# A change to a kernel

A Trainium2 kernel in raw Bass. Each change is traced through the code before it is run; then its result is given, and at the end why.

## The inputs

The reference program's inputs, by name, type and shape:

~~~text
x: float32 [32, 56, 128]
ctx_1024: float32 [32, 1500, 128]
mask_BxSxS2_if1: int32 [32, 56, 1500]
g_xattn: float32 [2]
g_ffn: float32 [2]
L0_xattn_qw: float32 [128, 128]
L0_xattn_qb: float32 [128]
L0_xattn_kw: float32 [128, 128]
L0_xattn_kb: float32 [128]
L0_xattn_vw: float32 [128, 128]
L0_xattn_vb: float32 [128]
L0_xattn_ow: float32 [128, 128]
L0_xattn_ob: float32 [128]
L0_ffn_w_ln1: float32 [128]
L0_ffn_Wq: float32 [128, 1024]
L0_ffn_Wkva: float32 [128, 48]
L0_ffn_Wkvb: float32 [16, 512]
L0_ffn_Wo: float32 [1024, 128]
L0_ffn_w_ln2: float32 [128]
L0_ffn_Wgate: float32 [128, 8]
L0_ffn_expert_bias: float32 [8]
L0_ffn_Wg: float32 [8, 128, 64]
L0_ffn_Wu: float32 [8, 128, 64]
L0_ffn_Wd: float32 [8, 64, 128]
L0_ffn_sWg: float32 [1, 128, 64]
L0_ffn_sWu: float32 [1, 128, 64]
L0_ffn_sWd: float32 [1, 64, 128]
L1_xattn_Wq: float32 [128, 128]
L1_xattn_bq: float32 [128]
L1_xattn_Wk: float32 [128, 128]
L1_xattn_bk: float32 [128]
L1_xattn_Wv: float32 [128, 128]
L1_xattn_bv: float32 [128]
L1_xattn_Wo: float32 [128, 128]
L1_xattn_bo: float32 [128]
L1_ffn_Wr: float32 [128, 8]
L1_ffn_W1: float32 [8, 128, 512]
L1_ffn_b1: float32 [8, 512]
L1_ffn_W2: float32 [8, 512, 128]
L1_ffn_b2: float32 [8, 128]
~~~

## The kernel

This version passes the check below. Parts that the changes do not touch are left out, as marked.

~~~python
from contextlib import ExitStack
import numpy as np
import concourse.bass as bass
from concourse import mybir
F32 = mybir.dt.float32
I32 = mybir.dt.int32
U32 = mybir.dt.uint32
BF16 = mybir.dt.bfloat16
ALU = mybir.AluOpType
ACT = mybir.ActivationFunctionType
AX = mybir.AxisListType
C = 128
# ... lines 13 to 16 left out
PAIRS = H // 2
ROWS = 2 * T
# ... lines 19 to 23 left out
SB = 3
SW = KEYS // SB
# ... lines 26 to 41 left out
E = 8
I0 = 64
# ... lines 44 to 50 left out
    def sem(name):
        mine.append(nc.alloc_semaphore(ph + name))
        return mine[-1]
# ... lines 54 to 62 left out
def load_next(block, nxt):
    @block.sync
    def _(sp):
        for dst, src in nxt["loads"]:
            sp.dma_start(dst[tuple(slice(None) for _ in dst.shape)], src).then_inc(nxt["w_dma"], 16)
def norm_phase(nc, res, src_gate, want_rms, ph, nxt):
    XT, XN, UPD = res["XT"], res["XN"], res["UPD"]
    tokens = res["tokens"]
    W, N = chunks_of(tokens)
    with ExitStack() as ctx:
        sem = phase_semaphores(nc, ctx, ph)
        sb = lambda n, s: ctx.enter_context(nc.sbuf_tensor(ph + n, s, F32))
        assert N <= 4
        NT, PER = tokens // ROWS, W // ROWS
# ... lines 77 to 95 left out
        block = ctx.enter_context(nc.Block())
        load_next(block, nxt)
        def cols(n):
            return slice(n * W, n * W + W)
        @block.gpsimd
        def _(pool):
            pool.memset(ones[:, :], 1.0).then_inc(ones_ready, 1)
        @block.tensor
        def _(pe):
            def squares_mean(rnd):
                for n in range(N):
                    pe.wait_ge(sq_ready, rnd * N + n + 1)
                    for t in range(PER):
                        mm = pe.matmul(var_ps[0:ROWS, n * PER + t:n * PER + t + 1], sq[:, n, t * ROWS:(t + 1) * ROWS], res["avg"][:, 0:1], start=True, stop=True)
                mm.then_inc(var_done, 1)
            def widen(rnd):
                for n in range(N):
                    pe.wait_ge(diag_ready, rnd * N + n + 1)
                    pe.matmul(mean_ps[:, n, 0:W], ones[:, :], diag[:, n, :, :].rearrange("r t q -> r (t q)"), start=True, stop=True).then_inc(wide_done, 1)
            for n in range(N):
                if src_gate is not None:
                    pe.wait_ge(x_ready, n + 1)
                pe.matmul(mean_ps[:, n, 0:W], res["avg"][:, :], XT[:, cols(n)], start=True, stop=True).then_inc(mean_done, 1)
            squares_mean(0)
            pe.wait_ge(ones_ready, 1)
            widen(0)
            if want_rms is not None:
                squares_mean(1)
                widen(1)
        @block.scalar
        def _(act):
            for n in range(N):
                act.wait_ge(dev_ready, n + 1)
                act.activation(sq[:, n, :], dev[:, n, :], ACT.Square).then_inc(sq_ready, 1)
            act.wait_ge(var_done, 1)
            act.activation(sd[:, :], var_ps[0:ROWS, 0:NT], ACT.Sqrt, bias=res["eps"][0:ROWS, 0:1]).then_inc(sd_ready, 1)
            if want_rms is not None:
                for n in range(N):
                    act.wait_ge(xn_ready, n + 1)
                    act.activation(sq[:, n, :], XN[:, cols(n)], ACT.Square).then_inc(sq_ready, 1)
                act.wait_ge(var_done, 2)
                act.activation(sd[:, :], var_ps[0:ROWS, 0:NT], ACT.Sqrt, bias=res["eps"][0:ROWS, 0:1]).then_inc(sd_ready, 1)
        @block.vector
        def _(dve):
# ... lines 140 to 144 left out
                    dve.tensor_tensor(diag[:, n, :, :], res["ident"][0:ROWS, 0:ROWS].unsqueeze(1).to_broadcast([ROWS, PER, ROWS]),
                                      sd[:, n * PER:(n + 1) * PER].unsqueeze(2).to_broadcast([ROWS, PER, ROWS]), ALU.mult).then_inc(diag_ready, 1)
# ... lines 147 to 164 left out
def load_phase(nc, res, ins, ph):
    with ExitStack() as ctx:
        sem = phase_semaphores(nc, ctx, ph)
# ... lines 168 to 170 left out
        block = ctx.enter_context(nc.Block())
# ... lines 172 to 174 left out
        def _(sp):
            for dst, src in todo:
                sp.dma_start(dst[:, :], src).then_inc(loaded, 16)
            sp.dma_start(qsel32[:, :, :], ins["qsel"]).then_inc(loaded, 16)
            sp.dma_start(res["gather"][:, :, :, :], ins["gather"]).then_inc(loaded, 16)
            sp.wait_ge(loaded, 16 * (len(todo) + 2))
        @block.vector
        def _(dve):
            dve.memset(res["avg"][:, :], 1.0 / C).then_inc(made, 1)
            dve.memset(res["eps"][:, :], EPS).then_inc(made, 1)
            dve.wait_ge(loaded, 16 * (len(todo) + 2))
            dve.tensor_copy(res["qsel"][:, :, :], qsel32[:, :, :]).then_inc(made, 1)
            dve.tensor_copy(res["identb"][:, :], res["ident"][:, :]).then_inc(made, 1)
        @block.scalar
        def _(act):
            act.wait_ge(loaded, 16 * (len(todo) + 2))
            act.activation(res["gates"][:, :], res["gates"][:, :], ACT.Tanh).then_inc(made, 1)
# ... lines 192 to 194 left out
def xattn_phase(nc, res, w, now, mask, ph):
    XN, UPD, B = res["XN"], res["UPD"], res["B"]
    tokens = res["tokens"]
    masked = mask is not None
    W, N = chunks_of(tokens)
    HALF = PAIRS // 2
    THIRDS = PAIRS * SB
    with ExitStack() as ctx:
        sem = phase_semaphores(nc, ctx, ph)
        sb = lambda n, s, d=F32: ctx.enter_context(nc.sbuf_tensor(ph + n, s, d))
        pb = lambda n, s: ctx.enter_context(nc.psum_tensor(ph + n, s, F32))
# ... lines 206 to 256 left out
        krest_ready = sem("krest_ready")
# ... lines 258 to 270 left out
        mT_ready = sem("mT_ready")
# ... lines 272 to 281 left out
        out_taken = sem("out_taken")
# ... lines 283 to 292 left out
        block = ctx.enter_context(nc.Block())
# ... lines 294 to 315 left out
        def _(sp):
# ... lines 317 to 342 left out
            sp.wait_ge(k2_ready, SB)
# ... lines 344 to 348 left out
            def batch(i, s, first, last):
                b = 2 * i + s
                final_pair = isinstance(i, int) and i == B // 2 - 1
                if not last:
                    sp.wait_ge(k2_ready, SB * (b + 2))
# ... lines 354 to 364 left out
        def _(pool):
# ... lines 366 to 374 left out
            def split_keys(b, s):
                for u in range(SB):
                    cols = slice(u * SW, (u + 1) * SW)
                    pool.wait_ge(krest_ready, SB * b + u + 1)
                    pool.tensor_tensor(kpart[:, s, 1, cols], krest[:, u, :], zero[:, 0:1].to_broadcast([C, SW]), ALU.add).then_inc(k1_ready, 1)
                    pool.wait_ge(k1_ready, SB * b + u + 1)
                    pool.tensor_tensor(kpart[:, s, 2, cols], krest[:, u, :], kpart[:, s, 1, cols], ALU.subtract).then_inc(k2_ready, 1)
            def make_mask(i, s, early_one):
# ... lines 383 to 386 left out
                pool.tensor_scalar(maskb[:, s, :].bitcast(F32), maskb[:, s, :], 0.0, MASKED, ALU.is_equal, ALU.mult).then_inc(mask_ready, 1)
            def make_pen0(b):
# ... lines 389 to 392 left out
                pool.tensor_scalar(pen0[:, :, :], maskT[:, :, :], 0.0, MASKED, ALU.is_equal, ALU.mult).then_inc(pen0_ready, 1)
            def make_pen(b, s, free):
# ... lines 395 to 397 left out
                pool.tensor_tensor(pen[:, s, :, :], pen0[:, :, :], live[:, :].unsqueeze(1).to_broadcast([C, KCH, T]), ALU.mult).then_inc(pen_ready, 1)
# ... lines 399 to 417 left out
        def _(pe):
            def keys(s, u):
                pe.matmul(m0_ps[:, 0:SW], wk[:, :], ctxT[:, s, u * SW:(u + 1) * SW], start=True, stop=True).then_inc(k_done, 1)
            def values(s, u):
                for jj in range(VJ):
                    j = u * VJ + jj
                    m = keys_of(j)
                    mm = pe.matmul(m1_ps[0:m, jj * C:(jj + 1) * C], ctxT[:, s, j * KC:j * KC + m], wv[:, :], start=True, stop=True)
                mm.then_inc(v_done, 1)
            def sum_penalties(b):
                pe.wait_ge(pen0_ready, b + 1)
                for j in range(KCH):
                    mm = pe.matmul(m0_ps[:, 0:T], ones[:, 0:C], pen0[:, j, :], start=(j == 0), stop=(j == KCH - 1))
                mm.then_inc(live_done, 1)
            def place_queries(b):
# ... lines 433 to 436 left out
                for p in range(PAIRS):
                    x = qlive[:, p // 2, :] if masked else qstack[:, p // 2, b * T:(b + 1) * T]
                    mm = pe.matmul(m1_ps[:, p * T:(p + 1) * T], res["qsel"][:, p % 2, :], x, start=True, stop=True)
                mm.then_inc(qpack_done, 1)
            def turn_maxima(b, g):
                bank = (m0_ps, m1_ps)[g]
                pe.wait_ge(mpart_ready, 2 * b + g + 1)
                for tt in range(HALF):
                    for r in (0, QW):
                        mm = pe.matmul(bank[r:r + 2, tt * T:(tt + 1) * T], mpart[:, g * HALF + tt, :], res["identb"][:, r:r + T], start=True, stop=True)
                mm.then_inc(mT_done, 1)
            def row_scores(i, s, t, k, first):
                b = 2 * i + s
                m = THIRDS * b + SB * t + k
                if t == 0 and k == 0:
                    pe.wait_ge(qpack_ready, 2 * b + 2)
                if b == 1 and t == 0 and k == 0:
                    pe.wait_ge(ones_dma, 64)
                if t % HALF == 0 and k == 0:
                    pe.wait_ge(kpack_dma[s][t // HALF], 16 * SLOTS * (i + 1))
                if not (first and t == 0 and k < 2):
                    pe.wait_ge(s_taken, m - 1)
                pe.matmul(row_ps[:, (SB * t + k) % 2, 0:SW], qpack[:, s, t, :, :].rearrange("x h q -> x (h q)"),
                          kpack[:, s, t, k * SW:(k + 1) * SW], start=True, stop=True).then_inc(s_done, 1)
            def key_scores(b, s, t, banks, first):
                n = PAIRS * b + t
                if t % HALF == 0 and banks[0] == 0:
                    pe.wait_ge(mT_ready, 4 * b + 2 * (t // HALF) + 2)
                    if masked and t == 0:
# ... lines 466 to 468 left out
                for k in banks:
                    whole = [j for j in range(k * TB, (k + 1) * TB) if keys_of(j) == KC]
                    for group in ([j for j in range(k * TB, (k + 1) * TB) if keys_of(j) < KC], whole):
# ... lines 472 to 474 left out
                        if masked:
                            pe.matmul(sT_ps[0:m, k, c0:c0 + len(group) * ROWS].rearrange("x (j h q) -> x j h q", h=2, q=T), res["identb"][:, 0:m],
                                      pen[:, s, j0:j0 + len(group), :].unsqueeze(2).to_broadcast([C, len(group), 2, T]), start=True, stop=False)
                        for j in group:
                            c = (j - k * TB) * ROWS
                            mm = pe.matmul(sT_ps[0:m, k, c:c + ROWS].rearrange("x (h q) -> x h q", q=T), kpack[:, s, t, j * KC:j * KC + m], qpack[:, s, t, :, 0:T],
                                           start=not masked, stop=(not masked or j == group[-1]))
                mm.then_inc(t_done, 1)
            def weigh(b, s, t, first):
                n = PAIRS * b + t
                pe.wait_ge(p_ready, 2 * n + 2)
                if t == 0:
                    pe.wait_ge(v_ready, SB * (b + 1))
                    if not first:
                        pe.wait_ge(pv_taken, 2 * b)
                if t == HALF:
                    pe.wait_ge(pv_taken, 2 * b + 1)
                for j in range(KCH):
                    g = j % 4
                    m = keys_of(j)
                    mm = pe.matmul(pv_ps[32 * g:32 * g + 32, (t % HALF) * ROWS:(t % HALF + 1) * ROWS], vx[0:m, s, j, t, :], pT[0:m, t % 2, j * ROWS:(j + 1) * ROWS], start=(j < 4), stop=(j >= KCH - 4))
                mm.then_inc(pv_done, 1)
# ... lines 497 to 507 left out
            def batch(i, s, first, last):
                b = 2 * i + s
                for t in range(PAIRS):
                    row_scores(i, s, t, 0, first)
                    if t == 0 and not last:
                        if not first:
                            pe.wait_ge(ctx_dma[1 - s], 16 * (i + s))
                        if b:
                            pe.wait_ge(mT_ready, 4 * b - 2)
                        keys(1 - s, 0)
                    if t == 1 and not last:
                        pe.wait_ge(krest_ready, SB * (b + 1) + 1)
                        keys(1 - s, 1)
                    if t == 2 and not last:
                        pe.wait_ge(krest_ready, SB * (b + 1) + 2)
                        keys(1 - s, 2)
                    if t == 3:
                        pe.wait_ge(v_ready, SB * b + 1)
                        values(s, 1)
                    if t == 4:
                        pe.wait_ge(v_ready, SB * b + 2)
                        values(s, 2)
                    if t == 5 and not last:
                        pe.wait_ge(v_ready, SB * b + 3)
                        place_queries(b + 1)
                    if t >= 5:
                        key_scores(b, s, t - 5, (0, 1), first)
                    elif not first:
                        key_scores(b - 1, 1 - s, t + PAIRS - 5, (0, 1), False)
                    row_scores(i, s, t, 1, first)
                    if t >= 5:
                        key_scores(b, s, t - 5, (2,), first)
                    elif not first:
                        key_scores(b - 1, 1 - s, t + PAIRS - 5, (2,), False)
                    if t == 6 and not first:
                        if last:
                            pe.wait_ge(v_ready, SB * b + 3)
# ... lines 545 to 566 stand in the diff
                        elif masked:
                            pe.wait_ge(qlive_ready, b + 2)
# ... lines 569 to 574 stand in the diff
            for n in range(N):
                pe.matmul(query_bank(n), wq[:, :], XN[:, n * W:(n + 1) * W], start=True, stop=True).then_inc(q_done, 1)
            for u in range(SB):
                if u:
                    pe.wait_ge(krest_ready, u)
                keys(0, u)
            pe.wait_ge(q2_ready, N)
            pe.wait_ge(set_up, SETUPS)
            for bank in (sT_ps[:, 0, :], sT_ps[:, 1, :], sT_ps[:, 2, :], m1_ps[:, :]):
                pe.matmul(bank, qpack[:, 0, 0, :, :].rearrange("x h q -> x (h q)"), ones[:, 0:512], start=True, stop=True)
            pe.wait_ge(krest_ready, SB)
            if masked:
                sum_penalties(0)
            place_queries(0)
            pe.wait_ge(ones_dma, 32)
            every_batch(batch)
            b = B - 1
            for t in range(6):
                if t == 0:
                    pe.wait_ge(out_taken, b)
                    turn_maxima(b, 1)
                if t < 5:
                    key_scores(b, 1, t + PAIRS - 5, (0, 1), False)
                    key_scores(b, 1, t + PAIRS - 5, (2,), False)
                weigh(b, 1, t + PAIRS - 6, False)
            pe.wait_ge(mT_ready, 4 * b + 4)
            select(b)
            project(b)
        @block.scalar
        def _(act):
# ... lines 605 to 612 left out
            def take_keys(b, s, u, packed):
                act.wait_ge(k_done, SB * b + u + 1)
# ... lines 615 to 618 left out
            def load_context(b, s):
                act.wait_ge(v_done, SB * (b - 1))
                act.dma_start(ctxT[:, s, :], w["ctxT"][bass.ds(b, 1), :, :].rearrange("a c k -> (a c) k")).then_inc(ctx_dma[s], 16)
            def take_values(b, s, u):
                act.wait_ge(v_done, SB * b + u + 1)
                act.activation(vx[:, s, u * VJ:(u + 1) * VJ, :, 0:2 * DH], m1_ps[:, :].rearrange("k (j p d) -> k j p d", p=PAIRS, d=2 * DH), ACT.Copy).then_inc(v_ready, 1)
            def take_queries(b, s):
                act.wait_ge(qpack_done, b + 1)
                for hh in range(2):
                    r = slice(hh * QW, hh * QW + QW)
                    act.activation(qpack[r, s, :, hh, 0:T], m1_ps[r, 0:PAIRS * T].rearrange("x (p q) -> x p q", q=T), ACT.Copy).then_inc(qpack_ready, 1)
            def take_maxima(b, s, g):
                bank = (m0_ps, m1_ps)[g]
                act.wait_ge(mT_done, 2 * b + g + 1)
                for hh in range(2):
                    r = slice(hh * QW, hh * QW + 2)
                    act.activation(qpack[r, s, g * HALF:(g + 1) * HALF, hh, 0:T], bank[r, 0:HALF * T].rearrange("x (p q) -> x p q", q=T), ACT.Copy).then_inc(mT_ready, 1)
            def take_pv(b, half):
                act.wait_ge(pv_done, PAIRS * b + HALF * (half + 1))
                act.activation(pv_sb[:, half, :], pv_ps[:, 0:HALF * ROWS], ACT.Copy).then_inc(pv_taken, 1)
# ... lines 639 to 641 left out
            def take_out(b):
                act.wait_ge(out_done, b + 1)
                act.activation(UPD[:, bass.ds(b * T, T)], m1_ps[:, 0:T], ACT.Identity, bias=bias[:, 2:3]).then_inc(out_taken, 1)
            def batch(i, s, first, last):
                b = 2 * i + s
                for t in range(PAIRS):
                    if t < SB and not last:
# ... lines 649 to 651 left out
                    if t == 5 and not last:
# ... lines 653 to 655 left out
                    elif not first:
# ... lines 657 to 674 left out
            for n in range(N):
                cols = slice(n * W, (n + 1) * W)
                act.wait_ge(q32_ready, n + 1)
                act.activation(qpart[:, 0, cols], q32[:, cols], ACT.Copy).then_inc(q0_ready, 1)
            for u in range(SB):
                take_keys(0, 0, u, None)
            for n in range(N):
                cols = slice(n * W, (n + 1) * W)
                act.wait_ge(qrest_ready, n + 1)
                act.activation(qpart[:, 1, cols], q32[:, cols], ACT.Copy).then_inc(q1_ready, 1)
# ... lines 685 to 698 left out
        def _(dve):
            def take_scores(b, s, t, k):
# ... lines 701 to 704 left out
                if masked:
# ... lines 706 to 708 left out
                    dve.tensor_tensor_reduce(scratch[:, turn, :], bank, maskb[:, s, k * SW:(k + 1) * SW].bitcast(F32), 1.0, -3.0e38, ALU.add, ALU.max, mxp[:, t, k:k + 1]).then_inc(s_taken, 1)
                else:
                    dve.tensor_reduce(mxp[:, t, k:k + 1], bank, AX.X, ALU.max).then_inc(s_taken, 1)
            def split_maxima(b, g):
                cols = slice(g * HALF, (g + 1) * HALF)
                n = 2 * b + g + 1
                dve.wait_ge(s_taken, THIRDS * b + SB * HALF * (g + 1))
                if masked:
                    dve.tensor_reduce(nmax0[:, :], mxp[:, cols, :], AX.X, ALU.max, negate=True).then_inc(nmax0_ready, 1)
                    dve.wait_ge(nmax0_ready, n)
                    dve.scalar_tensor_tensor(nmax[:, :], nmax0[:, :], -MASKED / 2, nmax0[:, :], ALU.is_lt, ALU.mult).then_inc(nmax_step, 1)
                else:
                    dve.tensor_reduce(nmax[:, :], mxp[:, cols, :], AX.X, ALU.max, negate=True).then_inc(nmax_step, 1)
                dve.wait_ge(nmax_step, n)
                dve.tensor_copy(mpart[:, cols, 0], nmax[:, :]).then_inc(mcast_ready, 1)
                dve.wait_ge(mcast_ready, n)
                dve.tensor_tensor(mpart[:, cols, 1], nmax[:, :], mpart[:, cols, 0], ALU.subtract).then_inc(mpart_ready, 1)
            def rest_of_keys(b, s, u):
                dve.wait_ge(k0_ready, SB * b + u + 1)
                if not (isinstance(b, int) and b == 0):
                    dve.wait_ge(k2_ready, SB * (b - 1) + u + 1)
                dve.scalar_tensor_tensor(krest[:, u, :], m0_ps[:, 0:SW], bias[:, 1:2], kpart[:, s, 0, u * SW:(u + 1) * SW], ALU.add, ALU.subtract).then_inc(krest_ready, 1)
            def find_live(b):
# ... lines 732 to 735 left out
                dve.scalar_tensor_tensor(qlive[:, :, :], m0_ps[0:3 * PAIR_ROWS, 0:T].unsqueeze(1).to_broadcast([3 * PAIR_ROWS, GROUPS, T]), MASKED * (KEYS - 0.5), qstack[:, :, bass.ds(b * T, T)], ALU.is_gt, ALU.mult).then_inc(qlive_ready, 1)
            def normalise(b):
# ... lines 738 to 740 left out
                dve.tensor_tensor(o_nrm[:, :], m1_ps[:, 0:ROWS], rrec[:, :], ALU.mult).then_inc(onrm_ready, 1)
            def join_heads(b):
                dve.wait_ge(oTa_ready, b + 1)
                dve.scalar_tensor_tensor(oT[:, :], o_nrm[:, T:ROWS], res["headsel"][:, 1:2], oTa[:, :], ALU.mult, ALU.add).then_inc(oT_ready, 1)
            def batch(i, s, first, last):
                b = 2 * i + s
                for t in range(PAIRS):
                    for k in range(SB):
# ... lines 749 to 751 left out
                        if k == 1 and t < SB and not last:
# ... lines 753 to 757 left out
                    if t == 3 and masked and not last:
                        find_live(b + 1)
            dve.wait_ge(w_dma, W_ALL)
            for n in range(N):
                dve.wait_ge(q_done, n + 1)
                cols = slice(n * W, (n + 1) * W)
                dve.tensor_scalar(q32[:, cols], query_bank(n), bias[:, 0:1], float(DH) ** -0.5, ALU.add, ALU.mult).then_inc(q32_ready, 1)
            for n in range(N):
                cols = slice(n * W, (n + 1) * W)
                dve.wait_ge(q32_ready, n + 1)
                dve.wait_ge(q0_ready, n + 1)
                dve.tensor_tensor(q32[:, cols], q32[:, cols], qpart[:, 0, cols], ALU.subtract).then_inc(qrest_ready, 1)
            for u in range(SB):
                rest_of_keys(0, 0, u)
            for n in range(N):
                cols = slice(n * W, (n + 1) * W)
                dve.wait_ge(qrest_ready, n + 1)
                dve.wait_ge(q1_ready, n + 1)
                dve.tensor_tensor(qpart[:, 2, cols], q32[:, cols], qpart[:, 1, cols], ALU.subtract).then_inc(q2_ready, 1)
            if masked:
# ... lines 778 to 783 left out
def rms_phase(nc, res, src, dst, w, ph, nxt):
    W, N = chunks_of(res["tokens"])
    NT, PER = res["tokens"] // ROWS, W // ROWS
    with ExitStack() as ctx:
        sem = phase_semaphores(nc, ctx, ph)
        sb = lambda n, s: ctx.enter_context(nc.sbuf_tensor(ph + n, s, F32))
        sq = sb("sq", [C, N, W])
        ones = sb("ones", [ROWS, C])
        sd = sb("sd", [ROWS, NT])
        diag = sb("diag", [ROWS, N, PER, ROWS])
        ms_ps = ctx.enter_context(nc.psum_tensor(ph + "ms", [C, 512], F32))
        wide_ps = ctx.enter_context(nc.psum_tensor(ph + "wide", [C, N, 512], F32))
# ... lines 796 to 803 left out
        block = ctx.enter_context(nc.Block())
        load_next(block, nxt)
        @block.gpsimd
        def _(pool):
            pool.memset(ones[:, :], 1.0).then_inc(ones_ready, 1)
        @block.tensor
        def _(pe):
            for n in range(N):
                pe.wait_ge(sq_ready, n + 1)
                for t in range(PER):
                    mm = pe.matmul(ms_ps[0:ROWS, n * PER + t:n * PER + t + 1], sq[:, n, t * ROWS:(t + 1) * ROWS], res["avg"][:, 0:1], start=True, stop=True)
            mm.then_inc(ms_done, 1)
            pe.wait_ge(ones_ready, 1)
            for n in range(N):
                pe.wait_ge(diag_ready, n + 1)
                pe.matmul(wide_ps[:, n, 0:W], ones[:, :], diag[:, n, :, :].rearrange("r t q -> r (t q)"), start=True, stop=True).then_inc(wide_done, 1)
        @block.scalar
        def _(act):
            for n in range(N):
                act.activation(sq[:, n, :], src[:, n * W:(n + 1) * W], ACT.Square).then_inc(sq_ready, 1)
            act.wait_ge(ms_done, 1)
            act.activation(sd[:, :], ms_ps[0:ROWS, 0:NT], ACT.Sqrt, bias=res["eps"][0:ROWS, 0:1]).then_inc(sd_ready, 1)
        @block.vector
        def _(dve):
            dve.wait_ge(sd_ready, 1)
            dve.reciprocal(sd[:, :], sd[:, :]).then_inc(rrms_ready, 1)
            dve.wait_ge(rrms_ready, 1)
            for n in range(N):
                dve.tensor_tensor(diag[:, n, :, :], res["ident"][0:ROWS, 0:ROWS].unsqueeze(1).to_broadcast([ROWS, PER, ROWS]),
                                  sd[:, n * PER:(n + 1) * PER].unsqueeze(2).to_broadcast([ROWS, PER, ROWS]), ALU.mult).then_inc(diag_ready, 1)
            for n in range(N):
                dve.wait_ge(wide_done, n + 1)
                dve.scalar_tensor_tensor(dst[:, n * W:(n + 1) * W], src[:, n * W:(n + 1) * W], w, wide_ps[:, n, 0:W], ALU.mult, ALU.mult).then_inc(dst_ready, 1)
class Steps:
    def __init__(self, eng, sem):
        self.eng, self.sem, self.n = eng, sem, 0
    def __call__(self, ins):
# ... lines 841 to 855 stand in the diff
        ("wgate", [C, E], w["wgate"]), ("ebias", [ROWS, E], w["ebias"]), ("iota", [ROWS, E], w["iota"]),
        ("wg", [C, G, C], w["wg"]),
        ("wu", [C, G, C], w["wu"]),
        ("wd", [C, G, C], w["wd"])])
def moe_phase(nc, res, now, ph):
    HN, UPD = res["HN"], res["UPD"]
    tokens = res["tokens"]
# ... lines 863 to 869 stand in the diff
        pb = lambda n, s: ctx.enter_context(nc.psum_tensor(ph + n, s, F32))
# ... lines 871 to 884 stand in the diff
        y_ps = pb("y_ps", [C, 512])
        r_ps = pb("r_ps", [C, 512])
        w_dma, NW = now["w_dma"], now["all"]
        logits_done = sem("logits_done")
        max_off = sem("max_off")
# ... lines 890 to 899 stand in the diff
        y_done = sem("y_done")
        y_taken = sem("y_taken")
# ... lines 902 to 961 stand in the diff
            step(dve.tensor_reduce(stat[:, :], probs[:, :, :], AX.X, ALU.max))
            dve.tensor_tensor(probs[:, :, :], probs[:, :, :], each(stat[:, :]), ALU.subtract).then_inc(max_off, 1)
            dve.wait_ge(exp_ready, 1)
# ... lines 965 to 990 stand in the diff
def expert_ffn_weights(nc, ctx, w, ph):
    return next_weights(nc, ctx, ph, [("wr", [C, E], w["wr"]), ("iota", [C, E], w["iota1"]), ("b2", [E, C], w["b2"]),
                                      ("w1", [C, E, F1], w["w1"]), ("w2", [C, E, FB, C], w["w2"])])
def expert_ffn_phase(nc, res, now, w, gate, out, ph):
    XT, XN = res["XT"], res["XN"]
    tokens, B = res["tokens"], res["B"]
    M = 64
    GROUP = 4
    with ExitStack() as ctx:
        sem = phase_semaphores(nc, ctx, ph)
        sb = lambda n, s, d=F32: ctx.enter_context(nc.sbuf_tensor(ph + n, s, d))
        pb = lambda n, s: ctx.enter_context(nc.psum_tensor(ph + n, s, F32))
        wr, iota, b2, w1, w2 = (now["t"][name] for name in ("wr", "iota", "b2", "w1", "w2"))
        ones = sb("ones", [B, M])
        pooled = sb("pooled", [C, B])
        lg = sb("lg", [B, 8])
        best = sb("best", [B, 8])
        where = sb("where", [B, 8], U32)
        wheref = sb("wheref", [B, 8])
        one_hot = sb("one_hot", [B, 2, 32])
        wt = sb("wt", [B, 4])
        comb = sb("comb", [B, E])
        combT = sb("combT", [E, B])
        diag = sb("diag", [B, 2, B])
        chosen = sb("chosen", [96, 2, B], BF16)
        b1x = sb("b1x", [96, F1])
        b1t = sb("b1t", [96, F1], BF16)
        b1u = sb("b1u", [96, F1], BF16)
        b1p = sb("b1p", [96, F1], BF16)
# ... lines 1020 to 1024 left out
        hid = sb("hid", [C, 2, F1])
# ... lines 1026 to 1029 left out
        y_ps = pb("y_ps", [C, 2, 512])
# ... lines 1031 to 1048 left out
        comb_ready = sem("comb_ready")
        combT_done = sem("combT_done")
        combT_ready = sem("combT_ready")
        spread = sem("spread")
# ... lines 1053 to 1057 left out
        hid_ready = sem("hid_ready")
        t_done = sem("t_done")
        hidT_ready = sem("hidT_ready")
        y_done = sem("y_done")
# ... lines 1062 to 1065 left out
        block = ctx.enter_context(nc.Block())
        @block.sync
        def _(sp):
            sp.wait_ge(b1_zero, 1)
            for g in range(3):
                sp.dma_start(b1x[32 * g:32 * g + E, :], w["b1"]).then_inc(b1_dma, 16)
            for q in range(B // GROUP):
                cols = slice(q * GROUP * T, (q + 1) * GROUP * T)
                sp.wait_ge(x_ready, GROUP * (q + 1))
                sp.dma_start(out[:, cols], XT[:, cols]).then_inc(stored, 16)
            sp.wait_ge(stored, 16 * (B // GROUP))
        @block.gpsimd
        def _(pool):
            pool.memset(b1x[:, :], 0.0).then_inc(b1_zero, 1)
            pool.memset(XN[:, tokens:tokens + M - T], 0.0).then_inc(pad_ready, 1)
            pool.memset(ones[:, :], 1.0).then_inc(pad_ready, 1)
            pool.wait_ge(b1_zero, 1)
            pool.wait_ge(pad_ready, 2)
            pool.tensor_copy(both[0:M, :], res["ident"][0:M, 0:M]).then_inc(both_ready, 1)
            pool.tensor_copy(both[M:C, :], res["ident"][M:C, M:C]).then_inc(both_ready, 1)
            pool.wait_ge(both_ready, 2)
            pool.wait_ge(b1_dma, 48)
            pool.tensor_copy(b1t[:, :], b1x[:, :]).then_inc(b1_step, 1)
            pool.wait_ge(b1_step, 1)
            pool.tensor_tensor(b1x[:, :], b1x[:, :], b1t[:, :], ALU.subtract).then_inc(b1_step, 1)
            pool.tensor_copy(b1p[0:32, :], b1t[0:32, :]).then_inc(b1_ready, 1)
            pool.wait_ge(b1_ready, 1)
            pool.wait_ge(b1_step, 2)
            pool.tensor_copy(b1u[:, :], b1x[:, :]).then_inc(b1_step, 1)
            pool.wait_ge(b1_step, 3)
            pool.tensor_copy(b1p[32:64, :], b1u[32:64, :]).then_inc(b1_ready, 1)
            pool.wait_ge(b1_ready, 2)
            pool.tensor_tensor(b1p[64:96, :], b1x[64:96, :], b1u[64:96, :], ALU.subtract).then_inc(b1_ready, 1)
        @block.tensor
        def _(pe):
            ident = res["ident"]
            pe.wait_ge(w_dma, NW)
            pe.wait_ge(pooled_ready, 1)
            pe.matmul(h_ps[0:B, 0, 0:E], pooled[:, :], wr[:, :], start=True, stop=True).then_inc(logits_done, 1)
# ... lines 1105 to 1109 left out
            def up(b):
# ... lines 1111 to 1116 left out
                if b >= 2:
                    pe.wait_ge(hid_ready, b - 1)
# ... lines 1119 to 1124 left out
            def turn(b):
                pe.wait_ge(hid_ready, b + 1)
# ... lines 1127 to 1131 left out
            def down(b):
                pe.wait_ge(hidT_ready, b + 1)
                pe.wait_ge(w2c_ready, 2 * b + 2)
                if b >= 2:
                    pe.wait_ge(y_ready, 2 * b - 2)
                for f in range(FB):
                    for k in range(2):
                        mm = pe.matmul(y_ps[M * k:M * k + M, b % 2, 0:C], hidT[:, b % 2, f, M * k:M * k + M], w2c[:, b % 2, k, f, :], start=(f == 0), stop=(f == FB - 1))
                mm.then_inc(y_done, 1)
# ... lines 1141 to 1145 left out
            for b in range(B + 3):
                if b < B:
                    up(b)
                if b == 0:
# ... lines 1150 to 1153 left out
                    mm.then_inc(spread, 1)
                    pe.wait_ge(comb_ready, 1)
                    pe.matmul(o_ps[0:E, 1, 0:B], comb[:, :], ident[0:B, 0:B], start=True, stop=True).then_inc(combT_done, 1)
# ... lines 1157 to 1160 left out
                if b == 1:
                    pe.wait_ge(factor_ready, 1)
                    pe.wait_ge(combT_ready, 1)
                    pe.matmul(o_ps[:, 0, 0:B], b2[:, :], combT[:, :], start=True, stop=True).then_inc(spread, 1)
# ... lines 1165 to 1170 left out
        def _(act):
            act.wait_ge(diff_ready, 1)
            act.activation(wt[:, 0:1], wt[:, 0:1], ACT.Exp).then_inc(exp_ready, 1)
            def copy_w2(b):
                if b >= 2:
                    act.wait_ge(y_done, b - 1)
                for k in range(2):
                    e = act.value_load(where[b:b + 1, k:k + 1], min_val=0, max_val=E - 1)
                    act.activation(w2c[:, b % 2, k, :, :], w2[:, bass.ds(e, 1), :, :].rearrange("x a f c -> x (a f) c"), ACT.Copy).then_inc(w2c_ready, 1)
            act.wait_ge(w_dma, NW)
            act.wait_ge(where_ready, 1)
            for b in range(B):
                act.wait_ge(h_done, b + 1)
                if b >= 2:
                    act.wait_ge(t_done, b - 1)
                act.activation(hid[:, b % 2, :], h_ps[:, b % 2, :], ACT.Gelu).then_inc(hid_ready, 1)
                copy_w2(b)
        @block.vector
        def _(dve):
            step = Steps(dve, route)
# ... lines 1191 to 1194 left out
            dve.tensor_scalar(pooled[:, :], pooled[:, :], 1.0 / T, None, ALU.mult).then_inc(pooled_ready, 1)
# ... lines 1196 to 1199 left out
            dve.max_index(where[:, :], best[:, :], lg[:, :]).then_inc(where_ready, 1)
# ... lines 1201 to 1209 left out
            dve.tensor_tensor(one_hot[:, 1, 0:E], iota[0:B, :], wheref[:, 1:2].to_broadcast([B, E]), ALU.is_equal).then_inc(hot_ready, 1)
            dve.tensor_tensor(wt[:, 0:1], best[:, 1:2], best[:, 0:1], ALU.subtract).then_inc(diff_ready, 1)
# ... lines 1212 to 1218 left out
            dve.tensor_tensor(diag[:, :, :], res["ident"][0:B, 0:B].unsqueeze(1).to_broadcast([B, 2, B]), wt[:, 2:4].unsqueeze(2).to_broadcast([B, 2, B]), ALU.mult).then_inc(diag_ready, 1)
# ... lines 1220 to 1242 left out
            def take_out(b):
                cols = slice(b * T, (b + 1) * T)
# ... lines 1245 to 1271 left out
def self_attention_phase(nc, res, now, ph):
    XN, HN, UPD = res["XN"], res["HN"], res["UPD"]
    NT = res["B"] // 2
    with ExitStack() as ctx:
        sem = phase_semaphores(nc, ctx, ph)
        sb = lambda n, s, d=F32: ctx.enter_context(nc.sbuf_tensor(ph + n, s, d))
        pb = lambda n, s: ctx.enter_context(nc.psum_tensor(ph + n, s, F32))
# ... lines 1279 to 1297 left out
        u_ps = pb("u_ps", [C, 512])
# ... lines 1299 to 1324 left out
        out_taken = sem("out_taken")
        block = ctx.enter_context(nc.Block())
# ... lines 1327 to 1344 left out
        def _(pool):
# ... lines 1346 to 1372 left out
        def _(pe):
# ... lines 1374 to 1448 left out
        def _(act):
            def slot(i, s):
                m = 2 * i + s
                if exists(m - 2):
                    act.wait_ge(sub_ready, m - 1)
                    act.activation(s_sb[:, s, :], s_sb[:, s, :], ACT.Exp, scale=float(NOPE + ROPE) ** -0.5).then_inc(e_ready, 1)
                if exists(m - 3):
                    act.wait_ge(pT_done, m - 2)
                    act.activation(pT[:, 1 - s, :].rearrange("r (k w) -> r k w", k=2), s_ps[0:ROWS, :, :], ACT.Copy).then_inc(pT_ready, 1)
                if exists(m - 1):
                    for b in range(2):
                        src = HN[:, bass.ds((m - 1) * ROWS + b * T, T)]
                        ins = act.activation(hs2[:, 1 - s, b, :, :], src.unsqueeze(1).to_broadcast([C, 2, T]), ACT.Copy)
                    ins.then_inc(hs_ready, 1)
                if exists(m - 3):
                    act.wait_ge(u_done, m - 2)
                    act.activation(uT[:, 1 - s, :], u_ps[:, 0:2 * ROWS], ACT.Copy).then_inc(u_ready, 1)
            over_slots(act, slot)
        @block.vector
        def _(dve):
# ... lines 1469 to 1481 left out
            def slot(i, s):
# ... lines 1483 to 1504 left out
                if exists(m - 4):
                    dve.wait_ge(out_done, m - 3)
                    cols = bass.ds((m - 4) * ROWS, ROWS)
# ... lines 1508 to 1568 left out
def lay_out_experts0(Wg, Wu, Wd, sWg, sWu, sWd):
    z = np.zeros((C, I0), np.float32)
    pair = lambda a: a.reshape(E // 2, 2, C, I0).transpose(2, 0, 1, 3).reshape(C, E // 2, C)
    up = lambda a, s: np.ascontiguousarray(np.concatenate([pair(a), np.concatenate([s[0], z], 1)[:, None]], 1))
    down = np.concatenate([Wd.reshape(E // 2, C, C).transpose(1, 0, 2), np.concatenate([sWd[0], z.T], 0)[:, None]], 1)
# ... lines 1574 to 1577 left out
        sb = lambda n, s: ctx.enter_context(nc.sbuf_tensor(n, s, F32))
        res = {"B": B, "tokens": tokens}
        for name, shape in (("XT", [C, tokens]), ("XN", [C, tokens + 8]), ("UPD", [C, tokens]), ("HN", [C, tokens]), ("gates", [C, 4]), ("avg", [C, C]), ("eps", [C, 1]),
                            ("ident", [C, C]), ("headsel", [C, 2]), ("gather", [C, 2, 2, 32]), ("rmsw", [C, 2])):
# ... lines 1582 to 1649 left out
~~~

## The check

Each version is built for the chip and then run in the instruction-level simulator with its race detector on. The run must end, and the outputs must be finite and agree with the reference within bounds. A version can fail by a data race, a semaphore race, a deadlock, NaN or inf, wrong values, a read of memory that it has not written, or a refusal by the build. The simulator fills memory that was never written with NaN and refuses most reads of bytes that still belong to an earlier tile.

## Change 1, to the kernel above

~~~diff
--- before.py
+++ after.py
@@ -545,22 +545,6 @@
                         else:
                             pe.wait_ge(qpack_ready, 2 * b + 4)
                         select(b - 1)
-                    if t >= 6:
-                        weigh(b, s, t - 6, first)
-                    elif not first:
-                        weigh(b - 1, 1 - s, t + PAIRS - 6, False)
-                    row_scores(i, s, t, 2, first)
-                    if t == 0 and not first:
-                        if b > 1:
-                            pe.wait_ge(out_taken, b - 1)
-                        turn_maxima(b - 1, 1)
-                    if t == 1:
-                        if not first:
-                            pe.wait_ge(mT_ready, 4 * b)
-                        values(s, 0)
-                    if t == 3 and masked and not last:
-                        pe.wait_ge(krest_ready, SB * (b + 1) + 3)
-                        sum_penalties(b + 1)
                     if t == 4:
                         if last:
                             pe.wait_ge(mT_ready, 4 * b - 2)
@@ -569,6 +553,22 @@
                         else:
                             pe.wait_ge(krest_ready, SB * (b + 1) + 3)
                         turn_maxima(b, 0)
+                    if t >= 6:
+                        weigh(b, s, t - 6, first)
+                    elif not first:
+                        weigh(b - 1, 1 - s, t + PAIRS - 6, False)
+                    if t == 0 and not first:
+                        if b > 1:
+                            pe.wait_ge(out_taken, b - 1)
+                        turn_maxima(b - 1, 1)
+                    row_scores(i, s, t, 2, first)
+                    if t == 1:
+                        if not first:
+                            pe.wait_ge(mT_ready, 4 * b)
+                        values(s, 0)
+                    if t == 3 and masked and not last:
+                        pe.wait_ge(krest_ready, SB * (b + 1) + 3)
+                        sum_penalties(b + 1)
                     if t == 7 and not first:
                         project(b - 1)
             pe.wait_ge(w_dma, W_ALL)
@@ -841,15 +841,16 @@
         self.n += 1
         ins.then_inc(self.sem, 1)
         self.eng.wait_ge(self.sem, self.n)
-def top_two(dve, step, values, best, where, wheref, iota, one_hot):
-    rows, tiles = values.shape[0], values.shape[1]
-    for t in range(tiles):
-        step(dve.max(best[:, t, :], values[:, t, :]))
-        step(dve.max_index(where[:, t, :], best[:, t, :], values[:, t, :]))
-    step(dve.tensor_copy(wheref, where))
-    io = iota.unsqueeze(1).to_broadcast([rows, tiles, E])
+def choose_two(dve, step, probs, rest, cand, best, first, iota, each):
+    x = probs
     for k in range(2):
-        step(dve.tensor_tensor(one_hot[:, k, :, :], io, wheref[:, :, k:k + 1].to_broadcast([rows, tiles, E]), ALU.is_equal))
+        step(dve.tensor_reduce(best[:, k, :], x, AX.X, ALU.max))
+        step(dve.tensor_tensor(cand, x, each(best[:, k, :]), ALU.is_equal))
+        step(dve.scalar_tensor_tensor(cand, cand, -float(E), iota, ALU.mult, ALU.add))
+        step(dve.tensor_reduce(first, cand, AX.X, ALU.min))
+        step(dve.tensor_tensor(cand, cand, each(first), ALU.is_equal))
+        step(dve.scalar_tensor_tensor(rest, cand, -4.0, x, ALU.mult, ALU.add))
+        x = rest
 def moe_weights(nc, ctx, w, ph):
     G = E // 2 + 1
     return next_weights(nc, ctx, ph, [
@@ -863,7 +864,10 @@
     NT = tokens // ROWS
     W, N = chunks_of(tokens)
     G = E // 2 + 1
+    PER = W // ROWS
     units = [(n, q) for n in range(N) for q in range(G)]
+    LEAD = 4
+    RING = LEAD + 2
     with ExitStack() as ctx:
         sem = phase_semaphores(nc, ctx, ph)
         sb = lambda n, s, d=F32: ctx.enter_context(nc.sbuf_tensor(ph + n, s, d))
@@ -871,14 +875,14 @@
         wgate, ebias, iota, wg, wu, wd = (now["t"][name] for name in ("wgate", "ebias", "iota", "wg", "wu", "wd"))
         probs = sb("probs", [ROWS, NT, E])
         stat = sb("stat", [ROWS, NT])
-        best = sb("best", [ROWS, NT, 8])
-        where = sb("where", [ROWS, NT, 8], U32)
-        wheref = sb("wheref", [ROWS, NT, 8])
-        one_hot = sb("one_hot", [ROWS, 2, NT, E])
+        best = sb("best", [ROWS, 2, NT])
+        first = sb("first", [ROWS, NT])
+        cand = sb("cand", [ROWS, NT, E])
+        rest = sb("rest", [ROWS, NT, E])
         comb = sb("comb", [ROWS, NT, E + 1])
         comb_wide = sb("comb_wide", [ROWS, NT, (E + 1) * I0])
-        sg = sb("sg", [C, 2, W])
-        hid = sb("hid", [C, 2, W])
+        hid = sb("hid", [C, RING, W])
+        up = sb("up", [C, RING, W])
         g_ps = pb("g_ps", [C, 2, 512])
         u_ps = pb("u_ps", [C, 2, 512])
         c_ps = pb("c_ps", [C, 2, 512])
@@ -890,10 +894,9 @@
         exp_ready = sem("exp_ready")
         route = sem("route")
         comb_ready = sem("comb_ready")
-        wide_even = sem("wide_even")
-        wide_odd = sem("wide_odd")
+        wide_ready = sem("wide_ready")
         g_done = sem("g_done")
-        sg_ready = sem("sg_ready")
+        up_ready = sem("up_ready")
         c_done = sem("c_done")
         hu_ready = sem("hu_ready")
         hid_ready = sem("hid_ready")
@@ -902,60 +905,68 @@
         block = ctx.enter_context(nc.Block())
         def width(q):
             return C if q < G - 1 else I0
+        def y_bank(n):
+            return (y_ps, r_ps)[n % 2][:, 0:W]
         @block.tensor
         def _(pe):
             pe.wait_ge(w_dma, NW)
             for t in range(NT):
                 mm = pe.matmul(r_ps[0:ROWS, t * E:(t + 1) * E], HN[:, t * ROWS:(t + 1) * ROWS], wgate[:, :], start=True, stop=True)
             mm.then_inc(logits_done, 1)
+            def gate_up(k):
+                n, q = units[k]
+                m = width(q)
+                x = HN[:, n * W:(n + 1) * W]
+                if k >= 2:
+                    pe.wait_ge(up_ready, 2 * (k - 1))
+                pe.matmul(g_ps[0:m, k % 2, 0:W], wg[:, q, 0:m], x, start=True, stop=True)
+                pe.matmul(u_ps[0:m, k % 2, 0:W], wu[:, q, 0:m], x, start=True, stop=True).then_inc(g_done, 1)
+            def spread(k):
+                n, q = units[k]
+                m = width(q)
+                pe.wait_ge(wide_ready, k + 1)
+                if k >= 2:
+                    pe.wait_ge(hid_ready, k - 1)
+                for tt in range(PER):
+                    mm = pe.transpose(c_ps[0:m, k % 2, tt * ROWS:(tt + 1) * ROWS], comb_wide[:, n * PER + tt, q * C:q * C + m], res["ident"][0:ROWS, 0:ROWS])
+                mm.then_inc(c_done, 1)
             def down(k):
                 n, q = units[k]
                 m = width(q)
                 pe.wait_ge(hid_ready, k + 1)
-                if q == 0 and n:
-                    pe.wait_ge(y_taken, n)
-                pe.matmul(y_ps[:, 0:W], wd[0:m, q, :], hid[0:m, k % 2, :], start=(q == 0), stop=(q == G - 1)).then_inc(y_done, 1)
-            for k, (n, q) in enumerate(units):
-                m = width(q)
-                x = HN[:, n * W:(n + 1) * W]
-                if k >= 2:
-                    pe.wait_ge(hu_ready, k - 1)
-                pe.matmul(g_ps[0:m, k % 2, 0:W], wg[:, q, 0:m], x, start=True, stop=True)
-                pe.matmul(u_ps[0:m, k % 2, 0:W], wu[:, q, 0:m], x, start=True, stop=True).then_inc(g_done, 1)
-                if k >= 2:
-                    pe.wait_ge(hid_ready, k - 1)
-                for tt in range(W // ROWS):
-                    tile = n * (W // ROWS) + tt
-                    if q == 0:
-                        pe.wait_ge(wide_odd if tile % 2 else wide_even, tile // 2 + 1)
-                    wide = comb_wide[:, tile, q * C:q * C + m]
-                    mm = pe.transpose(c_ps[0:m, k % 2, tt * ROWS:(tt + 1) * ROWS], wide, res["ident"][0:ROWS, 0:ROWS])
-                mm.then_inc(c_done, 1)
-                if k:
-                    down(k - 1)
-            down(len(units) - 1)
+                if q == 0 and n >= 2:
+                    pe.wait_ge(y_taken, n - 1)
+                pe.matmul(y_bank(n), wd[0:m, q, :], hid[0:m, k % RING, :], start=(q == 0), stop=(q == G - 1)).then_inc(y_done, 1)
+            for k in range(len(units) + LEAD + 1):
+                if k < len(units):
+                    gate_up(k)
+                if 0 <= k - LEAD < len(units):
+                    spread(k - LEAD)
+                if 0 <= k - LEAD - 1 < len(units):
+                    down(k - LEAD - 1)
         @block.gpsimd
         def _(pool):
             pool.wait_ge(comb_ready, 1)
-            for t in range(0, NT, 2):
-                pool.tensor_copy(comb_wide[:, t, :].rearrange("r (e i) -> r e i", i=I0), comb[:, t, :].unsqueeze(2).to_broadcast([ROWS, E + 1, I0])).then_inc(wide_even, 1)
+            for n, q in units:
+                e = slice(2 * q, 2 * q + width(q) // I0)
+                pool.tensor_copy(comb_wide[:, n * PER:(n + 1) * PER, q * C:q * C + width(q)].rearrange("r t (e i) -> r t e i", i=I0),
+                                 comb[:, n * PER:(n + 1) * PER, e].unsqueeze(3).to_broadcast([ROWS, PER, width(q) // I0, I0])).then_inc(wide_ready, 1)
         @block.scalar
         def _(act):
             act.wait_ge(max_off, 1)
             act.activation(probs[:, :, :], probs[:, :, :], ACT.Exp).then_inc(exp_ready, 1)
-            act.wait_ge(comb_ready, 1)
-            for t in range(1, NT, 2):
-                act.activation(comb_wide[:, t, :].rearrange("r (e i) -> r e i", i=I0), comb[:, t, :].unsqueeze(2).to_broadcast([ROWS, E + 1, I0]), ACT.Copy).then_inc(wide_odd, 1)
             for k, (n, q) in enumerate(units):
                 m = width(q)
                 act.wait_ge(g_done, k + 1)
-                if k >= 2:
-                    act.wait_ge(hu_ready, k - 1)
-                act.activation(sg[0:m, k % 2, :], g_ps[0:m, k % 2, 0:W], ACT.Silu).then_inc(sg_ready, 1)
+                if k >= RING:
+                    act.wait_ge(y_done, k - RING + 1)
+                act.activation(hid[0:m, k % RING, :], g_ps[0:m, k % 2, 0:W], ACT.Silu).then_inc(up_ready, 1)
+                act.activation(up[0:m, k % RING, :], u_ps[0:m, k % 2, 0:W], ACT.Copy).then_inc(up_ready, 1)
         @block.vector
         def _(dve):
             step = Steps(dve, route)
             each = lambda v: v.unsqueeze(2).to_broadcast([ROWS, NT, E])
+            step(dve.memset(comb[:, :, E:E + 1], 1.0))
             dve.wait_ge(w_dma, NW)
             dve.wait_ge(logits_done, 1)
             step(dve.tensor_tensor(probs[:, :, :], r_ps[0:ROWS, 0:NT * E].rearrange("r (t e) -> r t e", e=E), ebias[:, :].unsqueeze(1).to_broadcast([ROWS, NT, E]), ALU.add))
@@ -965,26 +976,23 @@
             step(dve.tensor_reduce(stat[:, :], probs[:, :, :], AX.X, ALU.add))
             step(dve.reciprocal(stat[:, :], stat[:, :]))
             step(dve.tensor_tensor(probs[:, :, :], probs[:, :, :], each(stat[:, :]), ALU.mult))
-            top_two(dve, step, probs[:, :, :], best[:, :, :], where[:, :, :], wheref[:, :, :], iota[:, :], one_hot[:, :, :, :])
-            step(dve.tensor_tensor(stat[:, :], best[:, :, 0], best[:, :, 1], ALU.add))
+            choose_two(dve, step, probs[:, :, :], rest[:, :, :], cand[:, :, :], best[:, :, :], first[:, :], iota[:, :].unsqueeze(1).to_broadcast([ROWS, NT, E]), each)
+            step(dve.tensor_tensor(stat[:, :], best[:, 0, :], best[:, 1, :], ALU.add))
             step(dve.reciprocal(stat[:, :], stat[:, :]))
-            step(dve.tensor_tensor(one_hot[:, 0, :, :], one_hot[:, 0, :, :], one_hot[:, 1, :, :], ALU.add))
-            step(dve.tensor_tensor(probs[:, :, :], probs[:, :, :], one_hot[:, 0, :, :], ALU.mult))
-            step(dve.memset(comb[:, :, E:E + 1], 1.0))
+            step(dve.scalar_tensor_tensor(probs[:, :, :], rest[:, :, :], 0.0, probs[:, :, :], ALU.is_lt, ALU.mult))
             dve.tensor_tensor(comb[:, :, 0:E], probs[:, :, :], each(stat[:, :]), ALU.mult).then_inc(comb_ready, 1)
             def take(n):
                 dve.wait_ge(y_done, (n + 1) * G)
                 cols = slice(n * W, (n + 1) * W)
-                dve.tensor_tensor(UPD[:, cols], UPD[:, cols], y_ps[:, 0:W], ALU.add).then_inc(y_taken, 1)
+                dve.tensor_tensor(UPD[:, cols], UPD[:, cols], y_bank(n), ALU.add).then_inc(y_taken, 1)
             for k, (n, q) in enumerate(units):
                 m = width(q)
-                dve.wait_ge(sg_ready, k + 1)
-                if k >= 2:
-                    dve.wait_ge(y_done, k - 1)
-                dve.tensor_tensor(hid[0:m, k % 2, :], sg[0:m, k % 2, :], u_ps[0:m, k % 2, 0:W], ALU.mult).then_inc(hu_ready, 1)
+                h = hid[0:m, k % RING, :]
+                dve.wait_ge(up_ready, 2 * (k + 1))
+                dve.tensor_tensor(h, h, up[0:m, k % RING, :], ALU.mult).then_inc(hu_ready, 1)
                 dve.wait_ge(hu_ready, k + 1)
                 dve.wait_ge(c_done, k + 1)
-                dve.tensor_tensor(hid[0:m, k % 2, :], hid[0:m, k % 2, :], c_ps[0:m, k % 2, 0:W], ALU.mult).then_inc(hid_ready, 1)
+                dve.tensor_tensor(h, h, c_ps[0:m, k % 2, 0:W], ALU.mult).then_inc(hid_ready, 1)
                 if q == 0 and n:
                     take(n - 1)
             take(N - 1)
~~~

### Trace

1. Hunks in order.
 - Cross-attention PE `batch`: `turn_maxima(b, 0)` at t=4 moves ahead of `weigh` and `row_scores(i, s, t, 2, first)`. `turn_maxima(b-1, 1)` at t=0 moves ahead of that same row score. `values` and `sum_penalties` stay behind it. Touches m0_ps, m1_ps, row_ps, mT_done.
 - `top_two` becomes `choose_two` (best, first, cand, rest).
 - MoE constants: PER, LEAD=4, RING=6.
 - MoE buffers: hid and up become [C, 6, W]; sg, where, wheref and one_hot go.
 - Semaphores: wide_ready replaces wide_even and wide_odd; up_ready replaces sg_ready.
 - PE split into gate_up, spread and down; y alternates y_ps and r_ps.
 - Pool writes all of comb_wide, per unit. ACT copies u_ps to up. DVE multiplies from SBUF, and comb's last column is set first.

2. Attention, banks. At t=4 `turn_maxima(b, 0)` writes m0_ps. Outside the last batch its nearest earlier users are keys u=2 (issued at t=2) and, if masked, `sum_penalties(b + 1)` (t=3). The waits `qlive_ready, b + 2`, or `krest_ready, SB * (b + 1) + 3`, or `mT_ready, 4 * b - 2` travel with the call. At t=0, m1_ps is guarded by `pe.wait_ge(out_taken, b - 1)`, which also travels. At t=1 `values(s, 0)` still waits `mT_ready, 4 * b`, after the turn at t=0. The banks stay covered.

3. Can the moved turn wait for something behind it? t reaches 7, and the 512-column bank limits fit PAIRS=8, HALF=4. `split_maxima(b, 0)` waits `s_taken >= THIRDS*b + 12`, which is t=0..3 with three k each, all issued before t=4. `split_maxima(b-1, 1)` needs all 24 of batch b-1, issued before batch b. So the data do not need the delayed row score. The remaining question is the DVE queue order: if DVE ran `take_scores(4, 2)` before `split_maxima(b, 0)`, PE would wait for ever, since row score (4, 2) now stands behind the turn. The DVE call sites are in left-out lines (749-751, 753-757). No printed line shows such a placement; this stays a residual risk.

4. Does take_maxima collide with the later row score? It writes `qpack[r, s, g * HALF:...]`. For g=0 that is t=0..3 of slot s, while row score (4, 2) reads t=4. For g=1 of batch b-1 it is the other slot. Disjoint. The row scores of t=0..3 are complete through s_taken, then mpart_ready. `weigh` touches pv_ps, pT and vx only, so swapping it with the turn shares no bank.

5. choose_two values. Trip k=0: cand is 1 where x equals the maximum, then `-E*cand + iota`. A match gives iota-8 and a non-match gives iota. With the expert index 0..7, matches are negative, and the minimum is the lowest matching index. Equality leaves exactly one 1. `rest = -4*cand + x` makes the chosen probability negative, since probabilities are at most 1. Trip k=1 uses x=rest; the maximum is the second probability, exact because 0*-4 added to x is x. The in-place `rest` write is elementwise at the same addresses. Finally `rest < 0` holds for exactly both winners, and probs is masked by it. stat is the sum of two exact probabilities. The result is the same top-two weighting, ties included.

6. choose_two shapes and order. `best[:, k, :]` is [ROWS, NT], and `each` unsqueezes it to [ROWS, NT, E]. iota is broadcast over NT. Every call goes through `step`, which increments route and waits for it. The Trainium skill's Vector page says the drain does not make a same-engine read after write safe; these waits supply the order. The last probs write is stepped before comb is written. rest is written in full at k=0 before being read at k=1; cand, first and best are likewise written first.

7. comb column E: `step(dve.memset(comb[:, :, E:E + 1], 1.0))` completes before anything else on DVE, so comb_ready covers it for Pool. Pool slices: q=0 takes e 0:2 and columns 0:128; q=4 takes e 8:9 and columns 512:576, which is (E+1)*I0 = 576. Dimensions are r, t, e, i: three free ones on each side. Both operands are SBUF, which GpSimd may access. Units advance in (n, q) order, so `wide_ready >= k+1` covers exactly tiles n*PER..n*PER+PER-1 and the columns that spread(k) reads.

8. g_ps and u_ps, two banks each. gate_up(2) waits up_ready 2: Silu and Copy of unit 0. gate_up(k) waits 2(k-1), both reads of unit k-2. No DVE instruction reads u_ps any more. c_ps: spread(2) waits hid_ready 1, the DVE multiply that read c_ps slot 0. Both close.

9. hid and up ring. ACT unit 6 writes slot 0 after `y_done >= 1`, which is down(0). down(0) waited hid_ready 1, which follows both DVE multiplies of unit 0, the first of which read up slot 0. Unit k waits k-5, which is down(k-6). DVE waits `2 * (k + 1)` on up_ready, so both ACT writes have landed; `hu_ready` orders the two multiplies. The slots are safe.

10. y banks. n=0 uses y_ps, n=1 r_ps, n=2 y_ps. r_ps first holds the logits, read by DVE's first probs op. down(5) waits hid_ready 6, which follows that op in a chain of completed steps. For n=2, down(10) waits y_taken 1, take(0)'s read. take(n) waits y_done (n+1)*G, the closing matmul with stop. Each group is alone in its bank, and its first matmul has start. DVE reads y_bank(n-1) while PE writes the other bank.

11. Deadlock in the first trips. PE issues gate_up(0), (1), then gate_up(2) needs ACT unit 0, which needs max_off. That needs only logits_done, already issued. ACT does not wait for routing after exp. spread(0) at iteration 4 needs Pool, which needs comb_ready; DVE reaches it with exp_ready. down(0) at iteration 5 follows spread(0).

12. Middle trip, G=5, n=1. DVE finishes unit 5, then take(0) waits y_done 5, down(4), issued at iteration 9. On the way gate_up(9) needs ACT unit 7, which needs y_done 2, down(1), at iteration 6. spread(5) needs hid_ready 4. down(4) needs hid_ready 5, done before take(0). down(5) at iteration 10 needs hid_ready 6, also before take(0). No cycle.

13. Last trip. The range is units+5, so spread's last is unit U-1 at iteration U+3 and down's last is U-1 at U+4. take(N-1) waits N*G = U, all issued. ACT unit U-1 waits y_done U-6, down(U-7), issued at iteration U-2, before gate_up(U-1). The tail drains.

14. Build matters. PSUM stays 2+2+2+1+1 = 8 banks. Transposes take [ROWS, m] fp32 with a ROWS identity into c_ps[0:m, ...], the form used before. The SBUF total cannot be formed from the printed lines; with W at most 512, hid plus up is at most 24,576 bytes per partition against 8,192 before, partly offset by the removed buffers. Semaphores drop by one. No printed line calls `top_two` any more.

15. Weighing. The riskiest new access is ACT's overwrite of hid and up slots, closed by `act.wait_ge(y_done, k - RING + 1)`. One open point is the unprinted DVE position of split_maxima relative to the third row score of t=0 and t=4; a late position would be a certain deadlock. Nothing printed shows one, so the forecast is a pass, with deadlock as the alternative.

Verdict before the run: it passes the check (chance of passing: 80 in 100).

### Result

The version passed the check. It also gave the right result on a Trainium2 chip.

## Why change 1 passed

A near version deadlocked:

~~~text
DeadlockException: Deadlock detected!
simulate(): machine quiescent with 44 timeline(s) still parked — deadlock:
  core 0 I-15991: parked on SemWait { wait: SyncWait { sync_type: semaphore, id: 106, ant_name: Some("p6_wide_ready"), wait_mode: sem_ge_imm, wait_value: Some(1), wait_reg: None }, receive_overhead_ns: 29 }
  core 0 I-16215: parked on SemWait { wait: SyncWait { sync_type: semaphore, id: 107, ant_name: Some("p6_g_done"), wait_mode: sem_ge_imm, wait_value: Some(6), wait_reg: None }, receive_overhead_ns: 8 }
~~~

From that version to this one:

~~~diff
--- before.py
+++ after.py
@@ -945,4 +945,11 @@
                 if 0 <= k - LEAD - 1 < len(units):
                     down(k - LEAD - 1)
+        @block.gpsimd
+        def _(pool):
+            pool.wait_ge(comb_ready, 1)
+            for n, q in units:
+                e = slice(2 * q, 2 * q + width(q) // I0)
+                pool.tensor_copy(comb_wide[:, n * PER:(n + 1) * PER, q * C:q * C + width(q)].rearrange("r t (e i) -> r t e i", i=I0),
+                                 comb[:, n * PER:(n + 1) * PER, e].unsqueeze(3).to_broadcast([ROWS, PER, width(q) // I0, I0])).then_inc(wide_ready, 1)
         @block.scalar
         def _(act):
~~~

The place that breaks most easily is the hand-over of `comb_wide`. The change drops `wide_even` and `wide_odd` and removes ACT's share of the copies, so `wide_ready` has only one source: the Pool loop ending in `.then_inc(wide_ready, 1)`. PE waits for it in `spread(k)` with `pe.wait_ge(wide_ready, k + 1)`.

The near version lacks that whole Pool block, and its message shows what follows. PE issues `gate_up(0)` to `gate_up(4)`, which takes `g_done` to 5. It then enters `spread(0)` and parks on `p6_wide_ready` at 1. ACT finishes units 0 to 4 and parks at unit 5 on `p6_g_done` at 6, which only `gate_up(5)`, behind the parked wait, would supply. The message names both semaphores and values. That nothing increments `wide_ready` is read from the code.

In this version Pool waits only for `comb_ready` and walks `for n, q in units`, the order PE uses. Its increment k+1 therefore stands for the tiles and columns that `spread(k)` transposes: columns `q * C:q * C + width(q)` of tiles `n * PER` to `n * PER + PER - 1`. The increment sits on the copy itself. By the GPSIMD page it fires once all eight cores' writes have landed. The deciding rule comes from the code: every awaited count needs a producer that does not itself depend on that wait or on anything behind it.

The trace in hindsight. Step 11 decided the deadlock question: "spread(0) at iteration 4 needs Pool, which needs comb_ready". Step 7 matched Pool's slices and counts to the reads. Step 15 ranked the `hid`/`up` ring as riskiest, while the near version shows the missing producer of `wide_ready`.

Step 11's "ACT does not wait for routing after exp" is false beyond units 0 to 4: unit 5 waits for `gate_up(5)`, which stands behind `spread(0)`, and at unit 6 `act.wait_ge(y_done, k - RING + 1)` waits for `down(0)`, hence for routing. Step 9 has this chain right, and no cycle arises.

Step 3 took PAIRS=8 by inference and left DVE's `split_maxima` call sites open. The pass settles that they cause no deadlock here. It also settles the SBUF fit left open in step 14. The ring counts in steps 12 and 13 recount correctly.

To carry over. When a change replaces the semaphores of a hand-over and moves all its copies to one engine, check that this engine's block exists, increments once per awaited unit in the waiter's order, and waits on nothing behind the waiter.
